# A change to a kernel

A Trainium2 kernel in Tile for eight cores. Each change is traced through the code before it is run; then its result is given, and at the end why.

## The inputs

From the reference program:

~~~python
kernel_name = 'mk_seq_postln_d1_jaxref_r8_c61703'
_drawn_inputs = setup_float32
def setup_float32(seed: int=0):
    np.random.seed(seed)
    _w = jnp.asarray
    def _L0_attn_setup():
        import jax, jax.numpy as jnp
        import numpy as np
        D_MODEL = 256
        N_HEADS = 16
        HEAD_DIM = D_MODEL // N_HEADS
        ROPE_THETA = 10000.0
        BATCH = 2
        SEQ_LEN = 256
        def _apply_rope(x):
            S = x.shape[2]
            inv_freq = 1.0 / ROPE_THETA ** (jnp.arange(0, HEAD_DIM, 2, dtype=jnp.float32) / HEAD_DIM)
            t = jnp.arange(S, dtype=jnp.float32)
            freqs = jnp.outer(t, inv_freq)
            cos = jnp.cos(freqs)
            sin = jnp.sin(freqs)
            x1 = x[..., 0::2]
            x2 = x[..., 1::2]
            rot = jnp.stack([x1 * cos - x2 * sin, x1 * sin + x2 * cos], axis=-1)
            return rot.reshape(x.shape)
        key = jax.random.key(0)
        ks = jax.random.split(key, 5)
        scale = 1.0 / np.sqrt(D_MODEL)
        x = jax.random.normal(ks[0], (BATCH, SEQ_LEN, D_MODEL), dtype=jnp.float32)
        Wq = jax.random.normal(ks[1], (D_MODEL, D_MODEL), dtype=jnp.float32) * scale
        Wk = jax.random.normal(ks[2], (D_MODEL, D_MODEL), dtype=jnp.float32) * scale
        Wv = jax.random.normal(ks[3], (D_MODEL, D_MODEL), dtype=jnp.float32) * scale
        Wo = jax.random.normal(ks[4], (D_MODEL, D_MODEL), dtype=jnp.float32) * scale
        return {'x': x, 'Wq': Wq, 'Wk': Wk, 'Wv': Wv, 'Wo': Wo}
    _L0_attn_in = _L0_attn_setup()
    def _L0_ffn_setup():
        import jax, jax.numpy as jnp
        import numpy as np
        def _sparsify_2to4(h):
            B, S, I = h.shape
            g = h.reshape(B, S, I // 4, 4)
            a = jnp.abs(g)
            _, idx = jax.lax.top_k(a, 2)
            pos = jnp.arange(4)
            mask = (pos == idx[..., 0:1]) | (pos == idx[..., 1:2])
            return (g * mask.astype(g.dtype)).reshape(B, S, I)
        key = jax.random.key(0)
        k1, k2, k3, k4 = jax.random.split(key, 4)
        B, S, H, I = (4, 256, 256, 1024)
        x = jax.random.normal(k1, (B, S, H), dtype=jnp.float32)
        w_gate = jax.random.normal(k2, (H, I), dtype=jnp.float32) / np.sqrt(H)
        w_up = jax.random.normal(k3, (H, I), dtype=jnp.float32) / np.sqrt(H)
        w_down = jax.random.normal(k4, (I, H), dtype=jnp.float32) / np.sqrt(I)
        return {'x': x, 'w_gate': w_gate, 'w_up': w_up, 'w_down': w_down}
    _L0_ffn_in = _L0_ffn_setup()
    _d = {'L0_attn_x': _L0_attn_in['x'], 'L0_attn_Wq': _L0_attn_in['Wq'], 'L0_attn_Wk': _L0_attn_in['Wk'], 'L0_attn_Wv': _L0_attn_in['Wv'], 'L0_attn_Wo': _L0_attn_in['Wo'], 'L0_ffn_w_gate': _L0_ffn_in['w_gate'], 'L0_ffn_w_up': _L0_ffn_in['w_up'], 'L0_ffn_w_down': _L0_ffn_in['w_down']}
    _x0 = _d['L0_attn_x']
    _d['L0_attn_x'] = jax.random.normal(jax.random.fold_in(jax.random.key(0), 1), (8, 512, 256), dtype=_x0.dtype)
    del _x0
    return _d
def setup_float32(seed=0):
    import zlib
    import numpy as np
    out = dict(_drawn_inputs(seed))
    spreads = {}
    factors = {}
    for name, (base, spread) in spreads.items():
        noise = np.random.default_rng([zlib.crc32(name.encode()), seed]).standard_normal(out[name].shape)
        drawn = base * np.exp(spread * noise) if base else spread * noise
        out[name] = jnp.asarray(drawn.astype(out[name].dtype))
    for name, factor in factors.items():
        out[name] = (out[name] * factor).astype(out[name].dtype)
    return out
def setup_inputs():
    return {k: jnp.asarray(v).astype(jnp.bfloat16) for k, v in setup_float32(0).items()}
~~~

## The kernel

This version passes the check below.

~~~python
import contextlib
import re
import ml_dtypes
import numpy as np
import concourse.bass as bass
from concourse import mybir
from concourse.libnrt import CoreAddress, get_dma_mask_from_physical, logical_to_physical_core_id
BF = mybir.dt.bfloat16
F32 = mybir.dt.float32
U16 = mybir.dt.uint16
U32 = mybir.dt.uint32
ALU = mybir.AluOpType
ACT = mybir.ActivationFunctionType
S, D, NH, HD, I = 512, 256, 16, 16, 1024
NB = 4
P = 128
def input_shard_spec():
    return {"L0_attn_x": (("core_a", "core_b", "hbm"), None, None)}
def _tables():
    inv = 1.0 / 10000.0 ** (np.arange(0, HD, 2, dtype=np.float64) / HD)
    ang = np.arange(S, dtype=np.float64)[None, :] * inv[:, None]
    cos = np.repeat(np.cos(ang), 2, axis=0)
    sin = np.repeat(np.sin(ang), 2, axis=0)
    rope = np.tile(np.concatenate([cos, sin], 0), (4, 1))
    d = np.zeros((32, 32))
    for j in range(8):
        e, o = 2 * j, 2 * j + 1
        for src, v in [(e, 1.0), (16 + o, -1.0)]:
            d[src, e] += v
            d[src, 16 + o] -= v
        for src, v in [(16 + e, 1.0), (o, 1.0)]:
            d[src, o] += v
            d[src, 16 + e] += v
    dd = np.kron(np.eye(4), d)
    return np.concatenate([np.eye(128), dd, -1e30 * np.tril(np.ones((128, 128)), -1), rope], 1).astype(ml_dtypes.bfloat16)
class Op:
    def __init__(self, name, eng, fn, deps, uses, at):
        self.name, self.eng, self.fn, self.deps, self.uses, self.at = name, eng, fn, deps, uses, at
        self.prio = 0.0
class Plan:
    HOP = 190.0
    SAME = {"PE": 0.0, "ACT": 100.0, "DVE": 60.0, "POOL": 100.0, "IN": 0.0}
    def __init__(self, singles, pairs):
        self.ops, self.by = [], {}
        self.free = {"one": list(singles), "pair": list(pairs)}
        self.jobs = {}
        self.bank = {}
    STAGES = (
        (r"(x\d|id|wk|wq|tab|wv|xr|wo|wg|wu|wd|w.T)$", None, -9.0),
        (r"(tx|xT)(\d)$", 2, -2.0),
        (r"(kp|qp|k2|kx|kd|qx)(\d)$", 2, -1.2),
        (r"(vp|va)(\d)$", 2, -1.1),
        (r"(s|e|m|m0|m1|pv)(\d)_\d_\d$", 2, -0.7),
        (r"(rec|at|ta|aT|z|x1|tb|x1T)(\d)$", 2, -0.5),
        (r"(bs|ba|ve|rs)a(\d)$", 2, -0.5),
        (r"(g|u|th|t1|sg|us|h)(\d)_\d$", 2, 0.3),
        (r"(a|mx|mn|c|wa|wb|dd|e|ka|kb|hk)(\d)[pq]?(_\d)?$", 2, 0.6),
        (r"(za|zd|own)(\d)$", 2, 1.4),
        (r"(bs|ba|ve|rs)f(\d)$", 2, 1.4),
    )
    def level(self, name):
        for pat, grp, lv in self.STAGES:
            m = re.match(pat, name)
            if m:
                return lv + (int(m.group(grp)) if grp else 0)
        return -9.0
    def given(self, name, at):
        self.op(name, {"IN": 0.0}, None, [], at=at)
    def job(self, name, kind="one"):
        self.jobs[name] = kind
    def op(self, name, eng, fn, deps, uses=(), at=0.0):
        o = Op(name, eng, fn, [self.by[d] for d in deps], list(uses), at)
        assert name not in self.by, name
        self.by[name] = o
        self.ops.append(o)
    def solve(self):
        for o in self.ops:
            o.prio = 0.0
        for o in reversed(self.ops):
            o.prio += min(o.eng.values())
            for d in o.deps:
                d.prio = max(d.prio, o.prio + self.HOP)
        for o in self.ops:
            o.prio -= 1e6 * self.level(o.name)
        users = {j: sum(j in o.uses for o in self.ops) for j in self.jobs}
        left = set(self.ops)
        end, on, order = {}, {}, []
        busy = dict.fromkeys(self.SAME, 0.0)
        freed = []
        t = 0.0
        while left:
            for e in [x for x in freed if x[0] <= t]:
                freed.remove(e)
                self.free[self.jobs[e[1]]].append(self.bank[e[1]])
            nxt = []
            started = False
            for o in sorted(left, key=lambda o: -o.prio):
                if any(d in left for d in o.deps):
                    continue
                want = [j for j in o.uses if j not in self.bank]
                best = None
                for e, dur in o.eng.items():
                    r = o.at
                    for d in o.deps:
                        r = max(r, end[d] + (self.SAME[e] if on[d] == e else 0.0 if on[d] == "IN" else self.HOP))
                    s = max(r, busy[e])
                    if best is None or s + dur < best[1]:
                        best = (s, s + dur, e)
                s, f, e = best
                if s > t:
                    nxt.append(s)
                    continue
                if any(len(self.free[self.jobs[j]]) < sum(self.jobs[k] == self.jobs[j] for k in want) for j in want):
                    continue
                for j in want:
                    self.bank[j] = self.free[self.jobs[j]].pop(0)
                left.discard(o)
                end[o], on[o] = t + o.eng[e], e
                if e != "IN":
                    busy[e] = end[o]
                order.append((t, len(order), o, e))
                for j in o.uses:
                    users[j] -= 1
                    if users[j] == 0:
                        freed.append((max(end[q] for q in end if j in q.uses) + self.HOP, j))
                started = True
            if started:
                continue
            nxt += [x[0] for x in freed if x[0] > t]
            nxt = [x for x in nxt if x > t]
            assert nxt, ("stuck", [o.name for o in left])
            t = min(nxt)
        self.order = [(o, e) for _, _, o, e in sorted(order, key=lambda x: (x[0], x[1])) if o.fn]
        self.span = max(end.values())
def kernel(tc, ins, outs):
    nc = tc.nc
    x, out = ins["L0_attn_x"], outs[0]
    ENG = {"PE": nc.tensor, "ACT": nc.scalar, "DVE": nc.vector, "POOL": nc.gpsimd}
    T = mybir.EngineType
    ALL = {T.PE, T.Activation, T.DVE, T.Pool}
    with contextlib.ExitStack() as st:
        sb = st.enter_context(tc.sbuf_pool(name="sb", bufs=1))
        pm = st.enter_context(tc.psum_pool(name="pm", bufs=1))
        def tile(name, shape, dt=BF):
            return sb.tile([P] + shape, dt, name=name)
        ones = [pm.tile([P, 512], F32, name="one%d" % k) for k in range(4)]
        pairs = [pm.tile([P, 2, 512], F32, name="pair%d" % k) for k in range(2)]
        plan = Plan(ones, pairs)
        tab = nc.inline_tensor(_tables(), name="tabs")
        consts = tile("consts", [896])
        ident, dmat, neg, rope = consts[:, 0:128], consts[:, 128:256], consts[:, 256:384], consts[:, 384:896]
        xs = tile("xs", [NB, D])
        w = {n: tile("w" + n, [2, D]) for n in "qkvo"}
        wg, wu, wd = tile("wg", [2, I]), tile("wu", [2, I]), tile("wd", [2, 4, D])
        def rows(nm):
            return ins["L0_" + nm][:, :].rearrange("(b p) d -> p b d", p=P)
        warm = tile("warm", [S])
        nc.vector.memset(warm[:].bitcast(U32), 0)
        for k in range(6):
            nc.tensor.matmul(ones[3][:], warm[:, 0:P], warm[:], start=True, stop=True)
        nc.sync.dma_start(xs[:, 0], x[0, 0:P, :])
        nc.scalar.dma_start(consts[:, 0:256], tab[:, 0:256])
        nc.sync.dma_start(w["k"][:], rows("attn_Wk"))
        nc.scalar.dma_start(w["q"][:], rows("attn_Wq"))
        nc.sync.dma_start(consts[:, 256:896], tab[:, 256:896])
        nc.sync.dma_start(w["v"][:], rows("attn_Wv"))
        nc.sync.dma_start(xs[:, 1:4], x[0, P:S, :].rearrange("(b p) d -> p b d", p=P))
        nc.sync.dma_start(w["o"][:], rows("attn_Wo"))
        nc.sync.dma_start(wg[:], rows("ffn_w_gate"))
        nc.sync.dma_start(wu[:], rows("ffn_w_up"))
        nc.sync.dma_start(wd[:], ins["L0_ffn_w_down"][:, :].rearrange("(a j r) h -> j a r h", j=P, r=4))
        for n, at in (("x0", 2200), ("id", 2700), ("wk", 3100), ("wq", 3600), ("tab", 4100), ("wv", 4500), ("xr", 5100), ("wo", 5500), ("wg", 7100), ("wu", 8700), ("wd", 10300)):
            plan.given(n, at)
        vaug = [tile("vaug%d" % b, [NH, HD + 1]) for b in range(NB)]
        for b in range(NB):
            nc.gpsimd.memset(vaug[b][:, :, HD : HD + 1], 1.0)
        mhalf = tile("mhalf", [1], F32)
        nc.gpsimd.memset(mhalf[:], -0.5)
        kd = [tile("kd%d" % b, [4, P]) for b in range(NB)]
        qx = [tile("qx%d" % b, [4, P]) for b in range(NB)]
        xT = [tile("xT%d" % b, [2, P]) for b in range(NB)]
        wqT, wkT = tile("wqT", [2, 2 * D]), tile("wkT", [2, 2 * D])
        wvT, woT = tile("wvT", [2, D]), tile("woT", [2, D])
        own = tile("own", [NB, D])
        gat = tile("gat", [NB, 8, D])
        op, B = plan.op, plan.bank
        def copy(eng, o, i):
            (eng.copy if eng is nc.scalar else eng.tensor_copy)(o, i)
        def tr_x(b):
            j = "tx%d" % b
            plan.job(j)
            def pe(_):
                ps = B[j][:].bitcast(BF)
                for ib in range(2):
                    nc.tensor.transpose(ps[:, ib * P : (ib + 1) * P], xs[:, b, ib * P : (ib + 1) * P], ident)
            op(j, {"PE": 150}, pe, ["x0" if b == 0 else "xr", "id"], [j])
            op(
                "xT%d" % b, {"DVE": 200, "ACT": 264},
                lambda e: copy(e, xT[b][:], B[j][:].bitcast(BF)[:, 0 : 2 * P].rearrange("p (i q) -> p i q", i=2)), [j], [j],
            )
        def tr_w(n, dst, dup):
            j = "tw" + n
            plan.job(j)
            def pe(_):
                ps = B[j][:].bitcast(BF)[:, 0 : 2 * D].rearrange("p (i q) -> p i q", i=2)
                for b in range(2):
                    for ib in range(2):
                        nc.tensor.transpose(ps[:, ib, b * P : (b + 1) * P], w[n][:, b, ib * P : (ib + 1) * P], ident)
            op(j, {"PE": 300}, pe, ["w" + n, "id"], [j])
            def ev(e):
                ps = B[j][:].bitcast(BF)[:, 0 : 2 * D].rearrange("p (i q) -> p i q", i=2)
                if not dup:
                    copy(e, dst[:], ps)
                else:
                    for ib in range(2):
                        o4 = dst[:, ib].rearrange("p (h t r) -> p h t r", t=2, r=HD)
                        copy(e, o4, ps[:, ib].rearrange("p (h r) -> p h r", r=HD).unsqueeze(2).to_broadcast([P, NH, 2, HD]))
            op("w%sT" % n, {"DVE": 662, "ACT": 956} if dup else {"DVE": 331, "ACT": 478}, ev, [j], [j])
        def proj(b):
            rp = rope[:, b * P : (b + 1) * P].unsqueeze(1).to_broadcast([P, 4, P])
            kx = tile("kx%d" % b, [4, P])
            jk, jq, j2 = "kp%d" % b, "qp%d" % b, "k2%d" % b
            for j in (jk, jq, j2):
                plan.job(j)
            def pe(j, wT):
                def f(_):
                    ps = B[j][:].rearrange("p (g q) -> p g q", g=4)
                    for g in range(4):
                        for ib in range(2):
                            nc.tensor.matmul(ps[:, g], wT[:, ib, g * P : (g + 1) * P], xT[b][:, ib], start=ib == 0, stop=ib == 1)
                return f
            op(jk, {"PE": 560}, pe(jk, wkT), ["xT%d" % b, "wkT"], [jk])
            op("kx%d" % b, {"DVE": 602}, lambda e: e.tensor_mul(kx[:], B[jk][:].rearrange("p (g q) -> p g q", g=4), rp), [jk, "tab"], [jk])
            op(jq, {"PE": 560}, pe(jq, wqT), ["xT%d" % b, "wqT"], [jq])
            op(j2, {"PE": 270}, lambda e: e.matmul(B[j2][:], dmat, kx[:].rearrange("p g q -> p (g q)"), start=True, stop=True), ["kx%d" % b, "id"], [j2])
            op("kd%d" % b, {"ACT": 478, "DVE": 602}, lambda e: copy(e, kd[b][:], B[j2][:].rearrange("p (g q) -> p g q", g=4)), [j2], [j2])
            op("qx%d" % b, {"DVE": 602}, lambda e: e.tensor_mul(qx[b][:], B[jq][:].rearrange("p (g q) -> p g q", g=4), rp), [jq, "tab"], [jq])
        def vproj(b):
            j = "vp%d" % b
            plan.job(j)
            def pe(_):
                for ib in range(2):
                    nc.tensor.matmul(B[j][:, 0:D], xT[b][:, ib], wvT[:, ib, :], start=ib == 0, stop=ib == 1)
            op(j, {"PE": 300}, pe, ["xT%d" % b, "wvT"], [j])
            op("va%d" % b, {"ACT": 264, "DVE": 331}, lambda e: copy(e, vaug[b][:, :, 0:HD], B[j][:, 0:D].rearrange("p (h r) -> p h r", h=NH)), [j], [j])
        exps = []
        def attention(i):
            kbs = [i] + list(range(i))
            work = [(kb, n) for kb in kbs for n in range(2)]
            jo = "o%d" % i
            plan.job(jo)
            pvs = []
            for kb, n in work:
                nm = "%d_%d_%d" % (i, kb, n)
                js = "s" + nm
                plan.job(js, "pair")
                pt = tile("pt" + nm, [2, 4, P])
                if kb == i:
                    def mask(_, js=js):
                        for t in range(2):
                            o = B[js][:, t].rearrange("p (g q) -> p g q", g=4)
                            nc.tensor.matmul(o, ident, neg.unsqueeze(1).to_broadcast([P, 4, P]), start=True, stop=False)
                    op("m" + nm, {"PE": 700}, mask, ["tab", "id"], [js])
                def sc(_, kb=kb, n=n, js=js):
                    sp = B[js][:].rearrange("p t (g q) -> p t g q", g=4)
                    for g in range(4):
                        for t in range(2):
                            r = slice(32 * (2 * n + t), 32 * (2 * n + t) + 32)
                            nc.tensor.matmul(sp[:, t, g], kd[kb][r, g], qx[i][r, g], start=kb != i, stop=kb != i or g == 3, tile_position=(r.start, 0))
                op(js, {"PE": 400}, sc, ["kd%d" % kb, "qx%d" % i] + (["m" + nm] if kb == i else []), [js])
                op(
                    "e" + nm, {"ACT": 904},
                    lambda e, pt=pt, js=js: e.activation(pt[:], B[js][:].rearrange("p t (g q) -> p t g q", g=4), ACT.Exp, scale=0.25),
                    [js], [js],
                )
                exps.append("e" + nm)
                last = ["e" + nm]
                pvs.append((kb, n, nm, pt, last))
            prev = []
            for kb, n, nm, pt, last in pvs:
                def pv(_, kb=kb, n=n, pt=pt):
                    o = B[jo][:, 0 : NH * (HD + 1)].rearrange("p (h r) -> p h r", h=NH)
                    for t in range(2):
                        for g in range(4):
                            h = 4 * g + 2 * n + t
                            nc.tensor.matmul(
                                o[:, h], pt[:, t, g], vaug[kb][:, h], start=(kb, n, t, g) == (i, 0, 0, 0), stop=(kb, n, t, g) == (kbs[-1], 1, 1, 3)
                            )
                op("pv" + nm, {"PE": 260}, pv, last + ["va%d" % kb] + prev, [jo])
                prev = ["pv" + nm]
            rec, at = tile("rec%d" % i, [NH, 1], F32), tile("at%d" % i, [D])
            aT, x1 = tile("aT%d" % i, [2, P]), tile("x1%d" % i, [D])
            jt, jz = "ta%d" % i, "z%d" % i
            plan.job(jt)
            plan.job(jz)
            o = lambda: B[jo][:, 0 : NH * (HD + 1)].rearrange("p (h r) -> p h r", h=NH)
            op("rec%d" % i, {"DVE": 165}, lambda e: e.reciprocal(rec[:], o()[:, :, HD : HD + 1]), prev, [jo])
            op(
                "at%d" % i, {"DVE": 335},
                lambda e: e.tensor_mul(at[:].rearrange("p (h r) -> p h r", h=NH), o()[:, :, 0:HD], rec[:].to_broadcast([P, NH, HD])),
                ["rec%d" % i], [jo],
            )
            def tp(_):
                for b in range(2):
                    nc.tensor.transpose(B[jt][:].bitcast(BF)[:, b * P : (b + 1) * P], at[:, b * P : (b + 1) * P], ident)
            op(jt, {"PE": 150}, tp, ["at%d" % i], [jt])
            op("aT%d" % i, {"DVE": 198, "ACT": 264}, lambda e: copy(e, aT[:].rearrange("p i q -> p (i q)"), B[jt][:].bitcast(BF)[:, 0:D]), [jt], [jt])
            def zz(_):
                z = B[jz][:, 0:D]
                for b in range(2):
                    nc.tensor.matmul(z, aT[:, b], woT[:, b], start=b == 0, stop=False)
                for b in range(2):
                    nc.tensor.matmul(z[:, b * P : (b + 1) * P], xT[i][:, b], ident, start=False, stop=b == 1)
            op(jz, {"PE": 560}, zz, ["aT%d" % i, "woT"], [jz])
            layernorm("a%d" % i, jz, x1[:], "x1%d" % i)
            return x1
        def layernorm(tg, jz, dst, name):
            stt, mv, ve, rs = (tile(n + tg, [k], F32) for n, k in (("stt", 6), ("mv", 2), ("ve", 1), ("rs", 1)))
            z = lambda: B[jz][:, 0:D]
            op("bs" + tg, {"DVE": 331}, lambda e: e.bn_stats(stt[:], z()), [jz], [jz])
            op("ba" + tg, {"DVE": 75}, lambda e: e.bn_aggr(mv[:], stt[:]), ["bs" + tg])
            op("ve" + tg, {"DVE": 69}, lambda e: e.tensor_scalar_add(ve[:], mv[:, 1:2], 1e-5), ["ba" + tg])
            op("rs" + tg, {"POOL": 505}, lambda e: e.tensor_tensor(rs[:], ve[:], mhalf[:], ALU.pow), ["ve" + tg])
            op(name, {"DVE": 452}, lambda e: e.tensor_scalar(dst, z(), mv[:, 0:1], rs[:], ALU.subtract, ALU.mult), ["rs" + tg], [jz])
        def ffn(i, x1):
            jt = "tb%d" % i
            plan.job(jt)
            x1T, h = tile("x1T%d" % i, [2, P]), tile("h%d" % i, [2, 4, P])
            def tp(_):
                for b in range(2):
                    nc.tensor.transpose(B[jt][:].bitcast(BF)[:, b * P : (b + 1) * P], x1[:, b * P : (b + 1) * P], ident)
            op(jt, {"PE": 150}, tp, ["x1%d" % i], [jt])
            op("x1T%d" % i, {"DVE": 198, "ACT": 264}, lambda e: copy(e, x1T[:].rearrange("p i q -> p (i q)"), B[jt][:].bitcast(BF)[:, 0:D]), [jt], [jt])
            for jb in range(2):
                nm = "%d_%d" % (i, jb)
                jg, ju = "g" + nm, "u" + nm
                for j, ww, wn in ((jg, wg, "wg"), (ju, wu, "wu")):
                    plan.job(j)
                    def gu(_, j=j, ww=ww, jb=jb):
                        ps = B[j][:].rearrange("p (r q) -> p r q", r=4)
                        for r in range(4):
                            for b in range(2):
                                nc.tensor.matmul(ps[:, r], ww[:, b, jb * 512 + r : (jb + 1) * 512 : 4], x1T[:, b], start=b == 0, stop=b == 1)
                    op(j, {"PE": 800}, gu, ["x1T%d" % i, wn], [j])
                v = lambda j: B[j][:].rearrange("p (r q) -> p r q", r=4)
                if i >= 2:
                    sg, us = tile("sg" + nm, [4, P]), tile("us" + nm, [4, P])
                    op("sg" + nm, {"ACT": 478}, lambda e, j=jg, sg=sg: e.activation(sg[:], v(j), ACT.Silu), [jg] + exps[-1:], [jg])
                    op("us" + nm, {"ACT": 478}, lambda e, j=ju, us=us: e.copy(us[:], v(j)), [ju], [ju])
                    op("h" + nm, {"DVE": 335}, lambda e, jb=jb, sg=sg, us=us: e.tensor_mul(h[:, jb], sg[:], us[:]), ["sg" + nm, "us" + nm])
                else:
                    th, t1 = tile("th" + nm, [4, P]), tile("t1" + nm, [4, P])
                    op("th" + nm, {"ACT": 478}, lambda e, j=jg, th=th: e.activation(th[:], v(j), ACT.Tanh, scale=0.5), [jg], [jg])
                    op("t1" + nm, {"DVE": 602}, lambda e, j=jg, th=th, t1=t1: e.scalar_tensor_tensor(t1[:], th[:], 1.0, v(j), ALU.add, ALU.mult), ["th" + nm], [jg])
                    op(
                        "h" + nm, {"DVE": 602},
                        lambda e, j=ju, jb=jb, t1=t1: e.scalar_tensor_tensor(h[:, jb], t1[:], 0.5, v(j), ALU.mult, ALU.mult),
                        ["t1" + nm, ju], [ju],
                    )
            for k, sl in ((("", slice(0, 2)),) if i < 3 else (("p", slice(0, 1)), ("q", slice(1, 2)))):
                n = sl.stop - sl.start
                q = "%d%s" % (i, k)
                a, mm, wl, kp, hk = (tile(t + q, [n, 4, P]) for t in ("a", "mm", "wl", "kp", "hk"))
                c, e2, dd = tile("c" + q, [n, 2, P]), tile("e" + q, [n, 2, P]), tile("dd" + q, [n, 1, P])
                hh = h[:, sl]
                ev, od = a[:, :, 0::2], a[:, :, 1::2]
                f = lambda cyc: {"DVE": 65 + cyc * n / 2}
                hd = ["h%d_%d" % (i, jb) for jb in range(sl.start, sl.stop)]
                op("a" + q, f(270), lambda e, a=a, hh=hh: e.tensor_single_scalar(a[:].bitcast(U16), hh.bitcast(U16), 0x7FFF, ALU.bitwise_and), hd)
                op("mx" + q, f(270), lambda e, mm=mm, ev=ev, od=od: e.tensor_tensor(mm[:, :, 0::3], ev, od, ALU.max), ["a" + q])
                op("mn" + q, f(270), lambda e, mm=mm, ev=ev, od=od: e.tensor_tensor(mm[:, :, 1:3], ev, od, ALU.min), ["a" + q])
                op("c" + q, f(270), lambda e, c=c, ev=ev, od=od: e.tensor_tensor(c[:], ev, od, ALU.is_ge), ["a" + q])
                op("wa" + q, f(270), lambda e, wl=wl, mm=mm: e.tensor_tensor(wl[:, :, 0:2], mm[:, :, 0:2], mm[:, :, 2:4], ALU.is_ge), ["mx" + q, "mn" + q])
                op("wb" + q, {"POOL": 500} if i < 3 else f(137), lambda e, wl=wl: e.tensor_scalar(wl[:, :, 2:4], wl[:, :, 0:2], -1.0, 1.0, ALU.mult, ALU.add), ["wa" + q])
                op("dd" + q, f(137), lambda e, wl=wl, dd=dd: e.tensor_sub(dd[:], wl[:, :, 0:1], wl[:, :, 1:2]), ["wa" + q])
                op("e" + q, f(270), lambda e, c=c, dd=dd, e2=e2, n=n: e.tensor_mul(e2[:], c[:], dd[:].to_broadcast([P, n, 2, P])), ["c" + q, "dd" + q])
                op("ka" + q, f(270), lambda e, kp=kp, wl=wl, e2=e2: e.tensor_add(kp[:, :, 0::2], wl[:, :, 1:3], e2[:]), ["wb" + q, "e" + q])
                op("kb" + q, {"POOL": 1100} if i < 3 else f(270), lambda e, kp=kp, wl=wl, e2=e2: e.tensor_sub(kp[:, :, 1::2], wl[:, :, 0::3], e2[:]), ["wb" + q, "e" + q])
                for m in range(n):
                    jb = sl.start + m
                    op("hk%d_%d" % (i, jb), {"POOL": 1100} if i < 3 and jb else {"DVE": 335}, lambda e, m=m, kp=kp, hk=hk, hh=hh: e.tensor_mul(hk[:, m], kp[:, m], hh[:, m]), ["ka" + q, "kb" + q])
                    hks[i, jb] = hk[:, m]
            return x1T
        hks = {}
        def down(i, x1T):
            jz = "zd%d" % i
            plan.job(jz)
            def mm(jb):
                def f(_):
                    z = B[jz][:, 0:D]
                    for r in range(4):
                        nc.tensor.matmul(z, hks[i, jb][:, r], wd[:, jb, r], start=jb + r == 0, stop=False)
                    if jb:
                        for b in range(2):
                            nc.tensor.matmul(z[:, b * P : (b + 1) * P], x1T[:, b], ident, start=False, stop=b == 1)
                return f
            op("za%d" % i, {"PE": 850}, mm(0), ["hk%d_0" % i, "wd"], [jz])
            op(jz, {"PE": 1060}, mm(1), ["hk%d_1" % i, "za%d" % i], [jz])
            layernorm("f%d" % i, jz, own[:, i], "own%d" % i)
        tr_x(0)
        tr_w("k", wkT, True)
        tr_w("q", wqT, True)
        tr_w("v", wvT, False)
        for b in range(1, NB):
            tr_x(b)
        tr_w("o", woT, False)
        for b in range(NB):
            proj(b)
            vproj(b)
        x1 = [attention(i) for i in range(NB)]
        x1T = [ffn(i, x1[i]) for i in range(NB)]
        for i in range(NB):
            down(i, x1T[i])
        plan.solve()
        def emit(part):
            with tc.manual_schedule(engines=ALL):
                for o, e in part:
                    o.fn(ENG[e])
        def ship(n, blks):
            lo, hi = blks[0], blks[-1] + 1
            nc.scalar.dma_start(out[0, lo * P : hi * P, :].rearrange("(b p) d -> p b d", p=P), own[:, lo:hi])
            recv = cc.sems[n]
            for arm in tc.SwitchCoreId([T.Pool, T.SP], n=128):
                rank = arm.logical % 8
                base = arm.logical - rank
                if rank:
                    peer = logical_to_physical_core_id(base, arm.node_id_4)
                    ca = CoreAddress.from_physical(peer)
                    mask = get_dma_mask_from_physical(arm.pa.phys, peer)
                    for b in blks:
                        cc.remote_dma(gat[:, b, rank], own[:, b], remote_sem=recv, pid=ca.pnc, routing_id=ca.rid, dma_engine_mask=mask)
                else:
                    if n == 0:
                        cc.wait_entry_barrier(synchronizes=[gat[:]])
                    inc = 0
                    for r in range(1, 8):
                        m = get_dma_mask_from_physical(logical_to_physical_core_id(base + r, arm.node_id_4), arm.pa.phys)
                        inc += bin(m).count("1") * len(blks)
                    cc.wait_inc(recv, inc, acquire=[gat[:, lo:hi]])
                    for b in blks:
                        nc.sync.dma_start(out[1:8, b * P : (b + 1) * P, :].rearrange("r p d -> p r d"), gat[:, b, 1:8])
        late = {"zd3", "bsf3", "baf3", "vef3", "rsf3", "own3"}
        with tc.collective(replica_groups=[list(range(8))], shared_outs=[gat[:]], sems=2) as cc:
            emit([x for x in plan.order if x[0].name not in late])
            ship(0, [0, 1, 2])
            emit([x for x in plan.order if x[0].name in late])
            ship(1, [3])
~~~

## The check

Each version is built for the chip and then run in the instruction-level simulator with its race detector on. The run must end, and the outputs must be finite and agree with the reference within bounds. A version can fail by a data race, a semaphore race, a deadlock, NaN or inf, wrong values, a read of memory that it has not written, or a refusal by the build. The simulator fills memory that was never written with NaN and refuses most reads of bytes that still belong to an earlier tile. Tile gives a tile its slot at its first write; tiles of one tag take their slots in the order in which the code first writes them, while other ready work may be reordered; a deadlock over slots is found when the kernel is built.

## Change 1, to the kernel above

~~~diff
--- before.py
+++ after.py
@@ -46,17 +46,17 @@
         self.jobs = {}
         self.bank = {}
     STAGES = (
-        (r"(x\d|id|wk|wq|tab|wv|xr|wo|wg|wu|wd|w.T)$", None, -9.0),
+        (r"(x\d|id|wk|wq|tab|wv|xr|wo|wg|wu|wd|w.T\d?)$", None, -9.0),
         (r"(tx|xT)(\d)$", 2, -2.0),
         (r"(kp|qp|k2|kx|kd|qx)(\d)$", 2, -1.2),
         (r"(vp|va)(\d)$", 2, -1.1),
         (r"(s|e|m|m0|m1|pv)(\d)_\d_\d$", 2, -0.7),
         (r"(rec|at|ta|aT|z|x1|tb|x1T)(\d)$", 2, -0.5),
-        (r"(bs|ba|ve|rs)a(\d)$", 2, -0.5),
+        (r"(bs|ba|nb|rs)a(\d)$", 2, -0.5),
         (r"(g|u|th|t1|sg|us|h)(\d)_\d$", 2, 0.3),
         (r"(a|mx|mn|c|wa|wb|dd|e|ka|kb|hk)(\d)[pq]?(_\d)?$", 2, 0.6),
         (r"(za|zd|own)(\d)$", 2, 1.4),
-        (r"(bs|ba|ve|rs)f(\d)$", 2, 1.4),
+        (r"(bs|ba|nb|rs)f(\d)$", 2, 1.4),
     )
     def level(self, name):
         for pat, grp, lv in self.STAGES:
@@ -174,8 +174,6 @@
         vaug = [tile("vaug%d" % b, [NH, HD + 1]) for b in range(NB)]
         for b in range(NB):
             nc.gpsimd.memset(vaug[b][:, :, HD : HD + 1], 1.0)
-        mhalf = tile("mhalf", [1], F32)
-        nc.gpsimd.memset(mhalf[:], -0.5)
         kd = [tile("kd%d" % b, [4, P]) for b in range(NB)]
         qx = [tile("qx%d" % b, [4, P]) for b in range(NB)]
         xT = [tile("xT%d" % b, [2, P]) for b in range(NB)]
@@ -207,15 +205,18 @@
                     for ib in range(2):
                         nc.tensor.transpose(ps[:, ib, b * P : (b + 1) * P], w[n][:, b, ib * P : (ib + 1) * P], ident)
             op(j, {"PE": 300}, pe, ["w" + n, "id"], [j])
-            def ev(e):
+            def ev(e, ib):
                 ps = B[j][:].bitcast(BF)[:, 0 : 2 * D].rearrange("p (i q) -> p i q", i=2)
                 if not dup:
                     copy(e, dst[:], ps)
                 else:
-                    for ib in range(2):
-                        o4 = dst[:, ib].rearrange("p (h t r) -> p h t r", t=2, r=HD)
-                        copy(e, o4, ps[:, ib].rearrange("p (h r) -> p h r", r=HD).unsqueeze(2).to_broadcast([P, NH, 2, HD]))
-            op("w%sT" % n, {"DVE": 662, "ACT": 956} if dup else {"DVE": 331, "ACT": 478}, ev, [j], [j])
+                    o4 = dst[:, ib].rearrange("p (h t r) -> p h t r", t=2, r=HD)
+                    copy(e, o4, ps[:, ib].rearrange("p (h r) -> p h r", r=HD).unsqueeze(2).to_broadcast([P, NH, 2, HD]))
+            if dup:
+                for ib in range(2):
+                    op("w%sT%d" % (n, ib), {"DVE": 331, "ACT": 478}, lambda e, ib=ib: ev(e, ib), [j], [j])
+            else:
+                op("w%sT" % n, {"DVE": 331, "ACT": 478}, lambda e: ev(e, 0), [j], [j])
         def proj(b):
             rp = rope[:, b * P : (b + 1) * P].unsqueeze(1).to_broadcast([P, 4, P])
             kx = tile("kx%d" % b, [4, P])
@@ -229,9 +230,9 @@
                         for ib in range(2):
                             nc.tensor.matmul(ps[:, g], wT[:, ib, g * P : (g + 1) * P], xT[b][:, ib], start=ib == 0, stop=ib == 1)
                 return f
-            op(jk, {"PE": 560}, pe(jk, wkT), ["xT%d" % b, "wkT"], [jk])
+            op(jk, {"PE": 560}, pe(jk, wkT), ["xT%d" % b, "wkT0", "wkT1"], [jk])
             op("kx%d" % b, {"DVE": 602}, lambda e: e.tensor_mul(kx[:], B[jk][:].rearrange("p (g q) -> p g q", g=4), rp), [jk, "tab"], [jk])
-            op(jq, {"PE": 560}, pe(jq, wqT), ["xT%d" % b, "wqT"], [jq])
+            op(jq, {"PE": 560}, pe(jq, wqT), ["xT%d" % b, "wqT0", "wqT1"], [jq])
             op(j2, {"PE": 270}, lambda e: e.matmul(B[j2][:], dmat, kx[:].rearrange("p g q -> p (g q)"), start=True, stop=True), ["kx%d" % b, "id"], [j2])
             op("kd%d" % b, {"ACT": 478, "DVE": 602}, lambda e: copy(e, kd[b][:], B[j2][:].rearrange("p (g q) -> p g q", g=4)), [j2], [j2])
             op("qx%d" % b, {"DVE": 602}, lambda e: e.tensor_mul(qx[b][:], B[jq][:].rearrange("p (g q) -> p g q", g=4), rp), [jq, "tab"], [jq])
@@ -315,13 +316,16 @@
             layernorm("a%d" % i, jz, x1[:], "x1%d" % i)
             return x1
         def layernorm(tg, jz, dst, name):
-            stt, mv, ve, rs = (tile(n + tg, [k], F32) for n, k in (("stt", 6), ("mv", 2), ("ve", 1), ("rs", 1)))
+            stt, mv, nb, rs = (tile(n + tg, [k], F32) for n, k in (("stt", 6), ("mv", 2), ("nb", 1), ("rs", 1)))
             z = lambda: B[jz][:, 0:D]
             op("bs" + tg, {"DVE": 331}, lambda e: e.bn_stats(stt[:], z()), [jz], [jz])
             op("ba" + tg, {"DVE": 75}, lambda e: e.bn_aggr(mv[:], stt[:]), ["bs" + tg])
-            op("ve" + tg, {"DVE": 69}, lambda e: e.tensor_scalar_add(ve[:], mv[:, 1:2], 1e-5), ["ba" + tg])
-            op("rs" + tg, {"POOL": 505}, lambda e: e.tensor_tensor(rs[:], ve[:], mhalf[:], ALU.pow), ["ve" + tg])
-            op(name, {"DVE": 452}, lambda e: e.tensor_scalar(dst, z(), mv[:, 0:1], rs[:], ALU.subtract, ALU.mult), ["rs" + tg], [jz])
+            op("rs" + tg, {"POOL": 505}, lambda e: e.tensor_scalar(rs[:], mv[:, 1:2], 1e-5, -0.5, ALU.add, ALU.pow), ["ba" + tg])
+            if tg in ("f0", "f1", "f2", "a3"):
+                op("nb" + tg, {"DVE": 70}, lambda e: e.scalar_tensor_tensor(nb[:], mv[:, 0:1], -1.0, rs[:], ALU.mult, ALU.mult), ["rs" + tg])
+                op(name, {"ACT": 290}, lambda e: e.activation(dst, z(), ACT.Identity, bias=nb[:], scale=rs[:]), ["nb" + tg], [jz])
+            else:
+                op(name, {"DVE": 452}, lambda e: e.tensor_scalar(dst, z(), mv[:, 0:1], rs[:], ALU.subtract, ALU.mult), ["rs" + tg], [jz])
         def ffn(i, x1):
             jt = "tb%d" % i
             plan.job(jt)
@@ -345,7 +349,7 @@
                 v = lambda j: B[j][:].rearrange("p (r q) -> p r q", r=4)
                 if i >= 2:
                     sg, us = tile("sg" + nm, [4, P]), tile("us" + nm, [4, P])
-                    op("sg" + nm, {"ACT": 478}, lambda e, j=jg, sg=sg: e.activation(sg[:], v(j), ACT.Silu), [jg] + exps[-1:], [jg])
+                    op("sg" + nm, {"ACT": 478}, lambda e, j=jg, sg=sg: e.activation(sg[:], v(j), ACT.Silu), [jg, "tl"], [jg])
                     op("us" + nm, {"ACT": 478}, lambda e, j=ju, us=us: e.copy(us[:], v(j)), [ju], [ju])
                     op("h" + nm, {"DVE": 335}, lambda e, jb=jb, sg=sg, us=us: e.tensor_mul(h[:, jb], sg[:], us[:]), ["sg" + nm, "us" + nm])
                 else:
@@ -365,20 +369,21 @@
                 hh = h[:, sl]
                 ev, od = a[:, :, 0::2], a[:, :, 1::2]
                 f = lambda cyc: {"DVE": 65 + cyc * n / 2}
+                f2 = lambda first: {"DVE": 65 + 135 * n, "POOL": 1105} if i < 3 else f(270)
                 hd = ["h%d_%d" % (i, jb) for jb in range(sl.start, sl.stop)]
                 op("a" + q, f(270), lambda e, a=a, hh=hh: e.tensor_single_scalar(a[:].bitcast(U16), hh.bitcast(U16), 0x7FFF, ALU.bitwise_and), hd)
                 op("mx" + q, f(270), lambda e, mm=mm, ev=ev, od=od: e.tensor_tensor(mm[:, :, 0::3], ev, od, ALU.max), ["a" + q])
                 op("mn" + q, f(270), lambda e, mm=mm, ev=ev, od=od: e.tensor_tensor(mm[:, :, 1:3], ev, od, ALU.min), ["a" + q])
                 op("c" + q, f(270), lambda e, c=c, ev=ev, od=od: e.tensor_tensor(c[:], ev, od, ALU.is_ge), ["a" + q])
                 op("wa" + q, f(270), lambda e, wl=wl, mm=mm: e.tensor_tensor(wl[:, :, 0:2], mm[:, :, 0:2], mm[:, :, 2:4], ALU.is_ge), ["mx" + q, "mn" + q])
-                op("wb" + q, {"POOL": 500} if i < 3 else f(137), lambda e, wl=wl: e.tensor_scalar(wl[:, :, 2:4], wl[:, :, 0:2], -1.0, 1.0, ALU.mult, ALU.add), ["wa" + q])
+                op("wb" + q, {"POOL": 580} if i < 3 else f(137), lambda e, wl=wl: e.tensor_scalar(wl[:, :, 2:4], wl[:, :, 0:2], -1.0, 1.0, ALU.mult, ALU.add), ["wa" + q])
                 op("dd" + q, f(137), lambda e, wl=wl, dd=dd: e.tensor_sub(dd[:], wl[:, :, 0:1], wl[:, :, 1:2]), ["wa" + q])
-                op("e" + q, f(270), lambda e, c=c, dd=dd, e2=e2, n=n: e.tensor_mul(e2[:], c[:], dd[:].to_broadcast([P, n, 2, P])), ["c" + q, "dd" + q])
-                op("ka" + q, f(270), lambda e, kp=kp, wl=wl, e2=e2: e.tensor_add(kp[:, :, 0::2], wl[:, :, 1:3], e2[:]), ["wb" + q, "e" + q])
-                op("kb" + q, {"POOL": 1100} if i < 3 else f(270), lambda e, kp=kp, wl=wl, e2=e2: e.tensor_sub(kp[:, :, 1::2], wl[:, :, 0::3], e2[:]), ["wb" + q, "e" + q])
+                op("e" + q, f2(1), lambda e, c=c, dd=dd, e2=e2, n=n: e.tensor_mul(e2[:], c[:], dd[:].to_broadcast([P, n, 2, P])), ["c" + q, "dd" + q])
+                op("ka" + q, f2(1), lambda e, kp=kp, wl=wl, e2=e2: e.tensor_add(kp[:, :, 0::2], wl[:, :, 1:3], e2[:]), ["wb" + q, "e" + q])
+                op("kb" + q, f2(0), lambda e, kp=kp, wl=wl, e2=e2: e.tensor_sub(kp[:, :, 1::2], wl[:, :, 0::3], e2[:]), ["wb" + q, "e" + q])
                 for m in range(n):
                     jb = sl.start + m
-                    op("hk%d_%d" % (i, jb), {"POOL": 1100} if i < 3 and jb else {"DVE": 335}, lambda e, m=m, kp=kp, hk=hk, hh=hh: e.tensor_mul(hk[:, m], kp[:, m], hh[:, m]), ["ka" + q, "kb" + q])
+                    op("hk%d_%d" % (i, jb), {"DVE": 335, "POOL": 1105} if i < 3 else {"DVE": 335}, lambda e, m=m, kp=kp, hk=hk, hh=hh: e.tensor_mul(hk[:, m], kp[:, m], hh[:, m]), ["ka" + q, "kb" + q])
                     hks[i, jb] = hk[:, m]
             return x1T
         hks = {}
@@ -388,11 +393,11 @@
             def mm(jb):
                 def f(_):
                     z = B[jz][:, 0:D]
+                    if not jb:
+                        for b in range(2):
+                            nc.tensor.matmul(z[:, b * P : (b + 1) * P], x1T[:, b], ident, start=b == 0, stop=False)
                     for r in range(4):
-                        nc.tensor.matmul(z, hks[i, jb][:, r], wd[:, jb, r], start=jb + r == 0, stop=False)
-                    if jb:
-                        for b in range(2):
-                            nc.tensor.matmul(z[:, b * P : (b + 1) * P], x1T[:, b], ident, start=False, stop=b == 1)
+                        nc.tensor.matmul(z, hks[i, jb][:, r], wd[:, jb, r], start=False, stop=jb + r == 4)
                 return f
             op("za%d" % i, {"PE": 850}, mm(0), ["hk%d_0" % i, "wd"], [jz])
             op(jz, {"PE": 1060}, mm(1), ["hk%d_1" % i, "za%d" % i], [jz])
@@ -408,7 +413,11 @@
             proj(b)
             vproj(b)
         x1 = [attention(i) for i in range(NB)]
-        x1T = [ffn(i, x1[i]) for i in range(NB)]
+        x1T = []
+        for i in range(NB):
+            if i == 2:
+                op("tl", {"ACT": 1283}, None, exps + ["th%d_%d" % (q, j) for q in range(2) for j in range(2)])
+            x1T.append(ffn(i, x1[i]))
         for i in range(NB):
             down(i, x1T[i])
         plan.solve()
@@ -439,7 +448,7 @@
                     cc.wait_inc(recv, inc, acquire=[gat[:, lo:hi]])
                     for b in blks:
                         nc.sync.dma_start(out[1:8, b * P : (b + 1) * P, :].rearrange("r p d -> p r d"), gat[:, b, 1:8])
-        late = {"zd3", "bsf3", "baf3", "vef3", "rsf3", "own3"}
+        late = {"zd3", "bsf3", "baf3", "rsf3", "own3"}
         with tc.collective(replica_groups=[list(range(8))], shared_outs=[gat[:]], sems=2) as cc:
             emit([x for x in plan.order if x[0].name not in late])
             ship(0, [0, 1, 2])
~~~

### Trace

1. The diff, hunk by hunk.
 - `STAGES`: `w.T\d?` admits `wkT0`; `ve` becomes `nb`.
 - The `mhalf` tile and its memset go.
 - `tr_w`: the doubled evacuation splits into two ops on one PSUM job, each writing one half `dst[:, ib]`.
 - `proj`: `kp` and `qp` depend on both halves.
 - `layernorm`: `ve` goes; `rs` is one Pool `tensor_scalar` (add, pow); for f0, f1, f2 and a3 a new `nb` feeds an ACT `Identity`.
 - `ffn`: `sg` waits on `tl`; `e`, `ka`, `kb` and `hk` may go to DVE or Pool for i < 3; `wb` has a new cost.
 - `down`: the residual matmuls move to the front of `za`.
 - `tl`: an ACT op with no function. `late` loses `vef3`.

2. The names. `wkT0` matches the first stage at -9. `nba3` and `nbf0` match their stages at 2.5 and 1.4. `tl` matches no pattern and gets -9 by the fallback. `tl` needs `exps` and `th0_0`, `th0_1`, `th1_0`, `th1_1`. It is made at i == 2, after all attention calls and `ffn(0)` and `ffn(1)`, so every `self.by[d]` lookup finds its key. Its function is `None`, and `if o.fn` drops it from the emitted order, so it emits nothing. No remaining line uses `wkT`, `wqT`, `vef` or `mhalf` as a dependency or operand in a stale way: the tile variables `wkT` and `wqT` remain, and `wvT` and `woT` are still op names.

3. The `tr_w` split. `op("w%sT%d" ...)` for ib = 0 writes `dst[:, 0]`, all 512 columns as 16 x 2 x 16; ib = 1 writes `dst[:, 1]`. The two cover the [2, 512] tile, and the `ib=ib` default binds each value. The matmuls read `wT[:, ib, ...]` after both. The non-doubled call passes ib = 0 and copies the whole `dst[:]`, as before. The bank has three users (`tw`, T0, T1), so `users[j]` falls 3, 2, 1, 0 and it is freed only after both reads.

4. Can the two halves collide in PSUM? The plan may put one on DVE and the other on ACT, and both read the same bank with no data dependency. The Trainium skill's PSUM page says that even read against read by two engines on one bank and quadrant raises a collision. Here the bank is one pool tile, and the framework's bank tracker serializes any same-bank pair of two engines within a tensor, reads included. The second read gets a wait on the first, so the parallelism planned may be lost, but the accesses are ordered.

5. The `down` accumulation. In `za`, b = 0 writes z[:, 0:128] with `start=True`; the Trainium skill's PSUM page says this clears the bits of the whole 2 KiB bank on the written quadrants, here all four. b = 1 writes z[:, 128:256] with `start=False`; its bits are clear, so it overwrites. Then r = 0..3 add 256 columns onto set bits. `zd` adds r = 0..3 for jb = 1; `jb + r == 4` is true only at jb = 1, r = 3, the last matmul. For jb = 0 the sum reaches 3 at most, so no early stop. Residual plus eight products appear once each. `x1T` is written before, since `hk` descends from it. No other job holds the bank between `za` and `zd`.

6. The new normalization. `rs = (var + 1e-5) ** -0.5` in fp32 from `mv[:, 1:2]`, which `bn_aggr` wrote. All operands are SBUF, as Pool requires; `pow` on Pool was used before with a tensor exponent, now with an immediate. `nb = (mean * -1) * rs`, then `Identity(rs * z + nb)` equals `(z - mean) * rs`. Bias and scale are [P, 1] fp32 pointers, a form the ScalarE page allows; identity is filler in every table set. ACT reads z in PSUM after DVE's `bs` through the chain `ba`, `rs`, `nb`.

 Is `nb` read where it was not written? For a0, a1, a2 and f3 the tile is neither written nor read. With no first write it takes no slot and nobody reads it.

7. The flexible engines. `e`, `ka`, `kb` and `hk` read `c`, `dd`, `wl`, `e2`, `kp` and `h`, all SBUF, as Pool requires. Each partition is served by the same Pool core in successive instructions, so consecutive Pool ops do not cross cores; waits come from tile dependencies. `kp` is written in two interleaved halves by `ka` and `kb`, which touch disjoint rows, and `hk` depends on both. For n = 2 `f2` gives 335 on DVE against 1105, a plan cost only.

8. Can `solve` get stuck on banks? `g2_*` and `u2_*` could hold all four single banks while `sg2` waits on `tl`. The `u` banks are freed by `us` with no wait on `tl`. `tl` needs the exps, which use pair banks only, and `th0`/`th1`. `kp3`, `qp3` and `k23` sit at level 1.8 and `g1` at 1.3, all ahead of `g2` at 2.3, so any freed bank goes to them first when ready. `g1` needs attention 1 only, ready before `x1T2` needs attention 2. A held `za` bank needs only `hk` of the second half; for i < 3 both `hk` follow from the same full chain, and for i = 3 `g3_1` and `u3_1` can still use remaining banks. No closed circle appears. The exact greedy timing is not computed here.

9. Emission order. The emitted list is sorted by start time, and an op starts only after its dependencies left `left`, so writers precede readers in program order. `late` holds `zd3`, `bsf3`, `baf3`, `rsf3` and `own3`; f3 is off the ACT list, so no `nbf3` op exists to be emitted ahead of `rsf3`. `own0` to `own2` are in the first part, before `ship(0)`, and `own3` before `ship(1)`. The remote counts are untouched.

10. Weighing. The riskiest new access is the pair of reads of one `tw` bank by possibly two engines; the same-bank serialization within a tensor closes it. The immediate `pow` on Pool and a planner dead end stay as small residual risks, with no printed line pointing to failure. The forecast is that the version builds, ends and matches.

Verdict before the run: it passes the check (chance of passing: 83 in 100).

### Result

The version was refused by the build.

~~~text
AssertionError: tensor_scalar on nc.gpsimd: op0=add and op1=pow must each be one of bypass, add, subtract, mult, max, min, is_equal, is_gt, is_ge, is_le, is_lt, the Pool engine's TENSOR_SCALAR op set (neuron-cc: NCC_IXCG966 "Instruction engine check failed (Pool)"; a bit-vector op pair is a Vector-engine-only form there, NCC_IBIR766). not_equal and the bit-vector ops run on nc.vector.tensor_scalar; divide, pow, mod and abs_max on neither engine's tensor_scalar
~~~

## Trying a fix

The message refuses a `tensor_scalar` on `nc.gpsimd` whose `op0=add` is allowed and whose `op1=pow` is not. The only printed call with that pair is the new `rs` op in `layernorm`: `e.tensor_scalar(rs[:], mv[:, 1:2], 1e-5, -0.5, ALU.add, ALU.pow)`, planned on `POOL` alone. It is reached in `emit`, after `plan.solve()` has returned. Before the change a DVE add made `ve`, and Pool took the power by `tensor_tensor` with `mhalf`. The message bars `pow` from `nc.vector.tensor_scalar` too, so moving the call does not help. A repair can supply an allowed add and the earlier tensor-exponent power. Both can run inside the one `rs` op, which keeps the change's shorter plan without `ve`. The other Pool `tensor_scalar`, `wb`, uses `mult` and `add`, both listed.

~~~diff
--- before.py
+++ after.py
@@ -175,4 +175,6 @@
         for b in range(NB):
             nc.gpsimd.memset(vaug[b][:, :, HD : HD + 1], 1.0)
+        mhalf = tile("mhalf", [1], F32)
+        nc.gpsimd.memset(mhalf[:], -0.5)
         kd = [tile("kd%d" % b, [4, P]) for b in range(NB)]
         qx = [tile("qx%d" % b, [4, P]) for b in range(NB)]
@@ -321,5 +323,8 @@
             op("bs" + tg, {"DVE": 331}, lambda e: e.bn_stats(stt[:], z()), [jz], [jz])
             op("ba" + tg, {"DVE": 75}, lambda e: e.bn_aggr(mv[:], stt[:]), ["bs" + tg])
-            op("rs" + tg, {"POOL": 505}, lambda e: e.tensor_scalar(rs[:], mv[:, 1:2], 1e-5, -0.5, ALU.add, ALU.pow), ["ba" + tg])
+            def root(e):
+                e.tensor_scalar(rs[:], mv[:, 1:2], 1.0, 1e-5, ALU.mult, ALU.add)
+                e.tensor_tensor(rs[:], rs[:], mhalf[:], ALU.pow)
+            op("rs" + tg, {"POOL": 505}, root, ["ba" + tg])
             if tg in ("f0", "f1", "f2", "a3"):
                 op("nb" + tg, {"DVE": 70}, lambda e: e.scalar_tensor_tensor(nb[:], mv[:, 0:1], -1.0, rs[:], ALU.mult, ALU.mult), ["rs" + tg])
~~~

The first Pool instruction writes var * 1 + 1e-5 with `wb`'s allowed pair; the second raises it to -0.5 in the form the passing kernel used. The second rewrites `rs` in place, one element per partition on the same Q7 core, and Tile orders the pair. Names, dependencies and costs stay, so `solve` gives the plan that already completed. Space grows by one fp32 per partition before padding. A later refusal of another moved operation is the main risk. Chance of passing: 88 in 100.

The patched version passed the check.

The run confirms that the refusal is gone and that the version builds, ends and matches; it was not run on a chip. The patch cures the fault for the check. It gives up the single Pool instruction and the removal of `mhalf`, while `rs` stays one plan op, still costed at 505. The add could also run as its own DVE op, as in the first kernel. Neither hunk was tested alone.

## Why change 1 failed

The rule comes from the build's message: an operation that one Pool instruction accepts is not thereby accepted by another, and `tensor_scalar` there has its own closed set for both operations. What protected these lines before the change was the instruction form. The first kernel added the epsilon on DVE and left the power to a Pool `tensor_tensor` with `mhalf` as exponent.

On a chip. The build refuses this version, so no program exists and nothing reaches a chip.

The trace in hindsight. Step 6 went wrong: "`pow` on Pool was used before with a tensor exponent, now with an immediate." It took legality from `tensor_tensor` to `tensor_scalar`, a different instruction, and otherwise checked only that the operands lie in SBUF. The printed code showed a warning: the first kernel spent a memset tile, an extra DVE op and a `tensor_tensor` to raise to -0.5, and its only Pool `tensor_scalar`, `wb`, uses `mult` and `add`. The op set itself is not printed in the code, so a reader had to know it. Step 10 named the immediate `pow` as a residual risk but ranked the two reads of one `tw` bank above it, and its forecast that the version builds was false.

Step 8 left the greedy timing uncomputed. `solve` runs before `emit`, so the refusal itself shows that the plan had completed, and the patched version keeps every name, dependency and cost of that plan. The bank reads of step 4 also stand in the patched version, which passed.

To carry over. When a change moves an ALU op to another instruction form or to another engine, check each of its ops, `op0` and `op1` alike, against the set of that instruction on that engine; acceptance of `pow` in Pool's `tensor_tensor` does not carry to `tensor_scalar`.
